# A change to a kernel

A Trainium2 kernel in raw Bass. Each change is traced through the code before it is run; then its result is given, and at the end why.

## The kernel

This version passes the check below. Parts that the changes do not touch are left out, as marked.

~~~python
import math
import concourse.bass as bass
from concourse import mybir
from contextlib import ExitStack
from dataclasses import dataclass
F32 = mybir.dt.float32
BF16 = mybir.dt.bfloat16
F32R = mybir.dt.float32r
I32 = mybir.dt.int32
ALU = mybir.AluOpType
ACT = mybir.ActivationFunctionType
AX = mybir.AxisListType
P = 128
# ... lines 14 to 33 left out
    def tile(self, half):
        return self.m + half * self.par
def step_at(n):
    return Step(n, n // 2, n % 2, (n // 2) % 2)
def graph_layers_kernel(nc, x, adj, ptr, Wq, bq, Wk, bk, Wv, bv, W, out):
    N, D = x.shape
    T = N // P
    HT = T // 2
    KD = D // P
    CH = 512
    BPC = CH // P
    NG = N // CH
    HALF = N // 2
    HC = HALF // CH
    NPTR = ptr.shape[0]
# ... lines 49 to 56 left out
    XW = D + 2
    HALFWAY = HT // 2
# ... lines 59 to 61 left out
    HALF_SCALE = 0.5 / float(D) ** 0.5
# ... lines 63 to 68 left out
    with ctx:
        def sb(name, shape, dt=F32):
            return ctx.enter_context(nc.sbuf_tensor(name, shape, dt))
        def sem(name):
            return ctx.enter_context(nc.semaphore(name))
# ... lines 74 to 77 left out
        w1 = sb("w1", [P, KD, D])
        bqk = sb("bqk", [P, 2, KD])
        junk = sb("junk", [P, 4, D], BF16)
        ident = sb("ident", [P, P])
        ident_b = sb("ident_b", [P, P], BF16)
        ones_b = sb("ones_b", [P, P], BF16)
        graph_col = sb("graph_col", [P, T])
# ... lines 85 to 87 left out
        ptr_f = sb("ptr_f", [P, NPTR])
        in_upper = sb("in_upper", [P, NPTR])
        below_end = sb("below_end", [P, NPTR])
        borders = sb("borders", [P, HT])
        border_hit = sb("border_hit", [P, HT])
        checks = sb("checks", [P, 4])
        fast = sb("fast", [P, 1], I32)
# ... lines 95 to 102 stand in the diff
        neg_top = sb("neg_top", [P, 2, 2])
        esum = sb("esum", [P, 2, 2, 2])
        tot = sb("tot", [P, 2])
# ... lines 106 to 112 left out
        v = [sb(f"v{i}", [P, T]) for i in range(9)]
        rec = sb("rec", [P, T])
        turn = sb("turn", [P, T])
# ... lines 116 to 121 stand in the diff
                             ("adjU", N * 4), ("small", 57 * P * 4)):
            region[name] = at
            at += -(-size_b // 32) * 32
        def place(name, shape, where, offset=0, dt=F32):
            return nc.alloc_sbuf_tensor_at(name, shape, dt, offset=region[where] + offset)
        values = place("values", [P, T, XW], "values")
# ... lines 128 to 134 stand in the diff
        def place_small(name, shape, dt=F32):
            words = 1
            for n in shape[1:]:
                words *= n
            first = next(small)
            for _ in range(-(-words // P) - 1):
                next(small)
            return place(name, shape, "small", first, dt)
        probT = place_small("probT", [P, 2, BPC, P])
        xt = place_small("xt", [P, 2, 2, D])
        x1 = place_small("x1", [P, 2, 2, XW])
        cent = place_small("cent", [P, 2, D])
# ... lines 147 to 153 stand in the diff
        far_part = place_small("far_part", [P, P])
        near_part = place_small("near_part", [P, P])
        q_low = place_small("q_low", [P, KD, P])
        stage_at = next(small)
        q_hi = place("q_hi", [P, KD, P], "small", stage_at, F32R)
        q_lo = place("q_lo", [P, KD, P], "small", stage_at + KD * P * 4, F32R)
        keysU_hi = place("keysU_hi", [P, KD, HALF], "keys", 0, F32R)
        keysU_lo = place("keysU_lo", [P, KD, HALF], "keys", KD * HALF * 4, F32R)
# ... lines 162 to 169 stand in the diff
        mask_c = place("mask_c", [P, CH], "scores")
        factor_c = place("factor_c", [P, CH], "scores", CH * 4)
        near_c = place("near_c", [P, CH], "scores", 2 * CH * 4)
        product = place("product", [P, T, XW], "low")
        X_hi = place("X_hi", [P, T, XW], "qx", 0, F32R)
# ... lines 175 to 185 left out
        qx_v = qx[:, :, :].rearrange("p (g j) c -> p g j c", j=BPC)
# ... lines 187 to 195 left out
        val_v = values[:, :, :].rearrange("p (g j) d -> p g j d", j=BPC)
        graph_t = graph_row[:, :].rearrange("p (t c) -> p t c", c=P)
        adjL_t = adjL[:, :, :].rearrange("p a (t c) -> p a t c", c=P)
        adjL_q = adjL[:, :, :].rearrange("p a (s f) -> p a s f", s=QD)
        first_adj = [adjL_q[:, 0], adj_1[:, :, :], adjL_q[:, 1], adj_3[:, :, :]]
        def psum(name, banks):
# ... lines 202 to 215 stand in the diff
        s_const = sem("vector_constants_ready")
        s_wt_ps = sem("weights_turned")
        s_wt_hi = sem("turned_weights_high_ready")
        s_wt = sem("turned_weights_ready")
        s_diag = sem("diag_ready")
        s_grow_ps = sem("graph_row_in_psum")
        s_grow = sem("graph_row_copied")
        s_fast = sem("path_chosen")
        s_var = sem("variance_ready")
        s_std = sem("deviation_ready")
        s_norm = sem("normalised")
        s_hT_ps = sem("h_turned")
        s_hT_hi = sem("hT_high_ready")
# ... lines 229 to 235 stand in the diff
        s_beside = sem("adj_upper_rest_in")
        s_adjL = [sem("adj_lower_in0"), sem("adj_lower_in1")]
        s_xt = [sem("x_pair_in0"), sem("x_pair_in1")]
# ... lines 239 to 241 left out
        s_qk_used = sem("scores_read")
        s_seen = sem("waits_carried_for_reduces")
        s_sync_seen = sem("waits_carried_for_addresses")
        s_maxU = sem("upper_maximum_ready")
        s_maxL = sem("lower_maximum_ready")
        s_expB = sem("upper_rest_exp_done")
        s_expU = sem("upper_exp_done")
# ... lines 249 to 268 left out
        g_qk_used = sem("general_scores_read")
# ... lines 270 to 296 left out
        def wait(eng, s, value):
            if not isinstance(value, int) or value > 0:
                eng.wait_ge(s, value)
# ... lines 300 to 326 left out
            return 16 * (s.n // 2 + 1) if isinstance(s.n, int) else s.n * 8 - 8 * s.par + 16
        block = ctx.enter_context(nc.Block())
        @block.sync
# ... lines 330 to 344 stand in the diff
            with sp.Fori(0, (NG - 2) // 2) as i:
                x_group(2 * i + 2, 0)
                x_group(2 * i + 3, 1)
            def x_pair(s):
                wait(sp, s_x1, 2 * s.n - 2)
                sp.dma_start(xt[:, s.par], x_halves[s.tile(HALFWAY)]).then_inc(s_xt[s.par], 16)
            def x1_store(s):
                sp.wait_ge(s_csq, s.n + 1)
                sp.dma_start(x1_halves[s.tile(HALFWAY)], x1[:, s.par]).then_inc(s_x1_out[s.par], 16)
# ... lines 354 to 362 left out
            def mean_adj(t, to, arrived):
                for a in (0, 2, 1, 3):
                    sp.dma_start(to[a * RB:(a + 1) * RB], adj_q[t, a]).then_inc(arrived, 16)
            sp.wait_ge(s_fast, 1)
            flag = sp.value_load(fast[0:1, 0:1], min_val=0, max_val=1)
            with sp.If(flag > 0):
                sp.dma_start(adjU[:, HALF:N], adj_t[HT][:, HALF:N]).then_inc(s_window, 16)
                sp.dma_start(adjU[:, 0:HALF], adj_t[HT][:, 0:HALF]).then_inc(s_beside, 16)
                sp.dma_start(adjL[:, 0], adj_t[0]).then_inc(s_adjL[0], 16)
                sp.wait_ge(s_v_ps, 2 * NG)
                def step(s):
                    nxt = s.plus(1)
                    if is_step(s, HT - 1):
# ... lines 376 to 379 left out
                        sp.wait_ge(s_qk_used, (HC + 1) * (HT - 1) + HC)
                        mean_adj(1, first_adj[1], d_adj_1)
                    else:
                        wait(sp, s_expL, s.n)
                        sp.dma_start(adjL[:, nxt.par], adj_t[nxt.tile(HALFWAY)]).then_inc(s_adjL[nxt.par], 16)
                        sp.wait_ge(s_qk_used, (HC + 1) * s.n + HC)
# ... lines 386 to 404 left out
            with sp.Else():
                sp.wait_ge(s_v_ps, 2 * NG)
                def pair(s):
                    x_pair(s)
                    for slot in range(2):
                        wait(sp, s_pT_ps, (2 * s.n + slot) * NG)
                        sp.dma_start(adjL[:, 0], adj_t[s.tile(HALFWAY) + HT * slot]).then_inc(g_adj, 16)
# ... lines 412 to 433 left out
            for g in range(NG):
                if g * BPC < FIRST_BATCH:
                    sp.wait_ge(s_out_first, g + 1)
                else:
                    sp.wait_ge(s_out, g + 1 - FIRST_BATCH // BPC)
                sp.dma_start(out_g[g], res[:, g * BPC:(g + 1) * BPC, 0:D]).then_inc(s_stored, 16)
            sp.wait_ge(s_stored, 16 * NG)
        @block.gpsimd
        def _(pool):
            pool.iota(row_no_i[:, :], pattern=[[P, T]], base=0, channel_multiplier=1).then_inc(s_rows, 1)
            pool.memset(ident[:, :], 0.0).then_inc(s_ident, 1)
            pool.memset(ones_b[:, :], 1.0).then_inc(s_ident, 1)
            pool.wait_ge(s_ident, 2)
            pool.affine_select(out=ident[:, :], in_=ident[:, :], compare_op=ALU.not_equal, fill=1.0, base=0,
                               pattern=[[-1, P]], channel_multiplier=1).then_inc(s_ident, 1)
            pool.memset(rec[:, :], 1.0)
            pool.memset(turn[:, :], 0.0)
# ... lines 451 to 457 stand in the diff
                always(pool)
                pool.tensor_copy(q_hi[:, :, :].rearrange("p k c -> p (k c)"), qx[:, t, 0:D])
                pool.drain()
                pool.tensor_tensor(q_lo[:, :, :].rearrange("p k c -> p (k c)"), qx[:, t, 0:D],
                                   q_hi[:, :, :].rearrange("p k c -> p (k c)").bitcast(F32), ALU.subtract)\
# ... lines 463 to 466 left out
            def points_whole(pieces):
                pool.wait_ge(s_scale, 1)
                for m, u in pieces:
# ... lines 470 to 475 left out
                    pool.tensor_tensor(X_lo[:, t, 0:D], product[:, t, 0:D], X_hi[:, t, 0:D].bitcast(F32),
                                       ALU.subtract).then_inc(s_early, 1)
# ... lines 478 to 486 left out
            with pool.If(flag > 0):
                def stage_pair(s):
                    wait(pool, s_qk, (HC + 1) * s.n)
                    stage(s.tile(HALFWAY) + HT)
                    stage_low(s.tile(HALFWAY))
                def mask_lower(s):
# ... lines 493 to 495 left out
                    pool.tensor_scalar(same[:, s.par, :], graph_t[:, low, :], graph_col[:, bass.ds(low, 1)], None,
                                       ALU.is_equal).then_inc(s_same, 1)
                    pool.drain()
                    wait(pool, s_maxL, s.n)
# ... lines 500 to 519 left out
                    if is_step(s, HT - 1):
                        points_whole(EARLY_PIECES[-4:])
# ... lines 522 to 528 stand in the diff
                def pair(s):
                    for slot in range(2):
                        wait(pool, g_qk, NG * (2 * s.n + slot))
                        stage(s.tile(HALFWAY) + HT * slot)
                        stage_low(s.tile(HALFWAY) + HT * slot)
                steps(pool, pair)
                points_whole(EARLY_PIECES)
                mean_part()
# ... lines 537 to 557 stand in the diff
                                            ident[:, :])
                last.then_inc(s_hT_ps, 1)
            def three(dst, a, b, a_cols, b_cols, k_first=True, k_last=True):
                for n, (i, j) in enumerate(((0, 0), (0, 1), (1, 0))):
# ... lines 562 to 608 stand in the diff
                wait(pe, s_mx, taken)
                for slot in range(2):
                    for k in range(KD):
                        last = pe.transpose(bank[b][:, (slot * KD + k) * P:(slot * KD + k + 1) * P],
                                            cent[:, slot, k * P:(k + 1) * P], ident[:, :])
# ... lines 614 to 623 left out
            def mean_chunk(t, par, q, n):
                if q == 0 and after(t, 3):
                    wait(pe, d_nom, t - 1)
# ... lines 627 to 717 left out
            with pe.Else():
                pe.wait_ge(s_v, 2 * NG)
                def pair(s):
                    for slot in range(2):
                        n = 2 * s.n + slot
                        pe.wait_ge(s_q, 2 * n + 2)
                        for c in range(NG):
                            wait(pe, g_qk_used, NG * n + c - 1)
# ... lines 726 to 736 left out
                        for c in range(NG):
                            wait(pe, s_pT, NG * n + c - 1)
# ... lines 739 to 743 left out
                            if c == 0:
                                wait(pe, s_x1, n - 1)
# ... lines 746 to 759 left out
                mean_part()
        @block.scalar
# ... lines 762 to 806 stand in the diff
                act.wait_ge(s_cT_ps, s.n + 1)
                act.copy(centT[:, s.mp].rearrange("p k u (h a) c -> p h a (k u) c", a=2)[:, :, s.par],
                         bank[b][:, :].rearrange("p (h n c) -> p h n c", h=2, c=RB)).then_inc(s_cT, 1)
            def cent_squares(s):
                act.wait_ge(s_cent, 2 * s.n + 2)
                always(act)
                for slot in range(2):
                    last = act.activation(junk[:, slot], cent[:, slot], ACT.Square,
                                          accum_out=x1[:, s.par, slot, D + 1:D + 2])
                last.then_inc(s_csq, 1)
            def product_out(s, b=7, to=product_slots):
# ... lines 818 to 821 left out
                for slot in range(2):
                    act.activation(junk[:, 2 + slot], bank[b][:, slot * D:(slot + 1) * D], ACT.Square,
                                   accum_out=sq2[:, kept + slot:kept + slot + 1])
                act.copy(to[:, two, s.m, 0:D], bank[b][:, :].rearrange("p (h d) -> p h d", h=2)).then_inc(s_mx, 1)
                act.drain()
                act.copy(msq_slots[:, two, s.m], sq2[:, kept:kept + 2]).then_inc(s_msq, 1)
            done = [0]
            def asked():
                done[0] += 1
                act.wait_ge(s_f, done[0])
# ... lines 832 to 835 left out
            def product_roots(batch):
                c = BATCH_COLS[batch]
                act.wait_ge(s_msq, 2 * BATCH_END[batch])
                act.activation(quarters(roots[:, 2])[c], msq_slots[c], ACT.Sqrt).then_inc(s_fa, 1)
            def points_high(m):
                for u in range(QD):
                    t = u * PAIRS + m
                    act.activation(X_hi[:, t, 0:D], product[:, t, 0:D], ACT.Copy, scale=v[8][:, t:t + 1]).then_inc(s_hi, 1)
            def point_logs(batch):
# ... lines 845 to 847 left out
                act.activation(quarters(v[5][:, :])[c], quarters(v[3][:, :])[c], ACT.Ln, scale=-1.0,
                               bias=ones[:, 0:1]).then_inc(s_fa, 1)
# ... lines 850 to 860 left out
            def mean_part():
# ... lines 862 to 931 left out
                for fn, src, dst in FINISH_FUNCTIONS:
                    function(fn, src, dst, mean_sq, slice(FIRST_BATCH, T))
            with act.If(flag > 0):
                def exp_upper_rest(s):
                    act.wait_ge(s_maxU, s.n + 1)
                    act.activation(adjU[:, 0:HALF], adjU[:, 0:HALF], ACT.Exp, scale=2.0 * FAR,
# ... lines 938 to 944 stand in the diff
                                   bias=neg_top[:, s.par, 0:1], accum_out=esum[:, s.par, 0, 1:2]).then_inc(s_own, 1)
                def exp_lower(s):
                    act.activation(adjL[:, s.par], adjL[:, s.par], ACT.Exp, scale=2.0 * FAR,
                                   bias=neg_top[:, s.par, 0:1], accum_out=esum[:, s.par, 0, 0:1]).then_inc(s_expL, 1)
                def step(s):
                    last_step = is_step(s, HT - 1)
                    for c in range(HC + 1):
# ... lines 952 to 962 left out
                        act.wait_ge(s_pT_ps, (HC + 1) * s.n + c + 1)
                        wait(act, s_pv, (HC + 1) * s.n + c - 1)
# ... lines 965 to 1004 left out
            with act.Else():
                def pair(s):
                    for slot in range(2):
                        n = 2 * s.n + slot
                        act.wait_ge(g_max, n + 1)
                        act.activation(adjL[:, 0, :], adjL[:, 0, :], ACT.Exp, scale=2.0, bias=neg_top[:, s.par, slot:slot + 1],
                                       accum_out=esum[:, s.par, slot, 0:1]).then_inc(g_exp, 1)
                        for c in range(NG):
                            act.wait_ge(s_pT_ps, NG * n + c + 1)
                            wait(act, s_pv, NG * n + c - 1)
# ... lines 1015 to 1023 left out
                act.copy(product[:, :, 0:D], qx[:, :, 0:D]).then_inc(g_moved, 1)
# ... lines 1025 to 1031 left out
                    adj_high(n)
                act.wait_ge(s_norms[1], 16 * QD * (PAIRS - BATCH_END[0]))
                norm_roots(1)
# ... lines 1035 to 1062 stand in the diff
                dve.memset(borders[:, i:i + 1], float((i + 1) * P))
            dve.wait_ge(s_rows, 1)
# ... lines 1065 to 1132 stand in the diff
                wait(dve, s_x1_out[s.par], 16 * s.m)
                dve.scalar_tensor_tensor(out=x1[:, s.par, slot, 0:D], in0=bank[b][:, 0:D], scalar=tot[:, slot:slot + 1],
                                         in1=xt[:, s.par, slot], op0=ALU.mult, op1=ALU.add).then_inc(s_x1, 1)
            def centre(s):
# ... lines 1137 to 1144 left out
                wait(dve, s_cT_ps, s.n)
                wait(dve, s_csq, s.n)
# ... lines 1147 to 1417 left out
            with dve.If(flag > 0):
                def scores_upper(s, between=None):
                    dve.wait_ge(s_window, 16 * s.n + 16)
                    wait(dve, s_pT_ps, (HC + 1) * (s.n - 2) + HC)
                    for c in range(HC):
                        if c >= 2 and between is not None:
                            between(c)
                        dve.wait_ge(s_qk, (HC + 1) * s.n + c + 1)
                        dve.sem_inc(s_seen, 1)
                        dve.tensor_tensor_reduce(out=scores[:, s.par, c * CH:(c + 1) * CH],
                                                 in0=adjU[:, HALF + c * CH:HALF + (c + 1) * CH],
                                                 in1=bank[1 + (s.par * (HC + 1) + c) % 2][:, :], scale=1.0,
                                                 scalar=-3.0e38, op0=ALU.add, op1=ALU.max,
                                                 accum_out=mx[:, c:c + 1]).then_inc(s_qk_used, 1)
                def scores_lower(s):
# ... lines 1433 to 1451 stand in the diff
                    dve.drain()
                    wait(dve, s_pT_ps, (HC + 1) * (s.n - 1))
                    dve.sem_inc(s_seen, 1)
                    dve.tensor_tensor_reduce(out=own[:, s.par, :], in0=far_part[:, :], in1=near_part[:, :], scale=1.0,
                                             scalar=-3.0e38, op0=ALU.add, op1=ALU.max, accum_out=top[:, :])
# ... lines 1457 to 1524 left out
            with dve.Else():
                def pair(s):
                    for slot in range(2):
                        n = 2 * s.n + slot
                        dve.wait_ge(g_adj, 16 * n + 16)
                        for c in range(NG):
                            cols = slice(c * CH, (c + 1) * CH)
                            dve.tensor_scalar(mask_c[:, :], graph_row[:, cols],
                                              graph_col[:, bass.ds(s.tile(HALFWAY) + HT * slot, 1)], None, ALU.is_equal)
# ... lines 1534 to 1540 stand in the diff
                            dve.tensor_tensor_reduce(out=adjL[:, 0, cols], in0=adjL[:, 0, cols], in1=near_c[:, :], scale=1.0,
                                                     scalar=-3.0e38, op0=ALU.add, op1=ALU.max, accum_out=mx[:, c:c + 1])
                            dve.drain()
                        dve.tensor_reduce(top[:, :], mx[:, 0:NG], AX.X, ALU.max)
                        dve.drain()
                        dve.tensor_scalar(neg_top[:, s.par, slot:slot + 1], top[:, :], -2.0, None, ALU.mult).then_inc(g_max, 1)
                        dve.wait_ge(g_exp, n + 1)
                        for c in range(NG):
                            cols = slice(c * CH, (c + 1) * CH)
                            dve.tensor_scalar(mask_c[:, :], graph_row[:, cols],
                                              graph_col[:, bass.ds(s.tile(HALFWAY) + HT * slot, 1)], None, ALU.is_equal)
# ... lines 1552 to 1589 left out
~~~

## The check

Each version is built for the chip and then run in the instruction-level simulator with its race detector on. The run must end, and the outputs must be finite and agree with the reference within bounds. A version can fail by a data race, a semaphore race, a deadlock, NaN or inf, wrong values, a read of memory that it has not written, or a refusal by the build. The simulator fills memory that was never written with NaN and refuses most reads of bytes that still belong to an earlier tile.

## Change 1, to the kernel above

~~~diff
--- before.py
+++ after.py
@@ -95,8 +95,8 @@
         ln_eps = sb("ln_eps", [P, 1])
         ones = sb("ones", [P, 1])
         bnst = sb("bnst", [P, BPC, 6])
-        mv = sb("mv", [P, BPC, 2])
-        rstd = sb("rstd", [P, BPC])
+        mv = sb("mv", [P, 2, BPC, 2])
+        rstd = sb("rstd", [P, 2, BPC])
         mx = sb("mx", [P, 8])
         top = sb("top", [P, 1])
         least = sb("least", [P, 1])
@@ -116,6 +116,8 @@
         sgn = sb("sgn", [P, 2, 2])
         size = sb("size", [P, 2, 2])
         norms_in = sb("norms_in", [P, T, 2])
+        bias_q, row_w = sgn[:, 0, :], size
+        up_bias = mx[:, HC:HC + 2]
         region, at = {}, -(-nc.sbuf_base // 32) * 32
         for name, size_b in (("keys", 2 * KD * HALF * 4), ("low", HT * XW * 4), ("values", T * XW * 4), ("qx", T * XW * 4),
                              ("graph", N * 2), ("adjL", 2 * N * 4), ("scores", 2 * HALF * 4),
@@ -128,7 +130,7 @@
         qx = place("qx", [P, T, XW], "qx")
         graph_row = place("graph_row", [P, N], "graph", dt=BF16)
         xin = place("xin", [P, 2, BPC, D], "adjL", N * 4)
-        w_raw = place("w_raw", [P, 3, KD, D], "scores")
+        w_raw = place("w_raw", [P, 3, KD, D], "keys")
         counts = place("counts", [P, T, NPTR], "adjU")
         border_eq = place("border_eq", [P, HT, NPTR], "adjL")
         small = iter(range(0, 57 * P * 4, P * 4))
@@ -147,7 +149,7 @@
         centT_at = next(small)
         small = iter(range(centT_at + 2 * KD * QD * P * 4, 57 * P * 4, P * 4))
         centT = place("centT", [P, 2, KD, QD, QD, RB], "small", centT_at)
-        bv_row = place("bv_row", [P, 2, D], "small", centT_at)
+        bv_row = place("bv_row", [P, XW], "small", centT_at)
         diag = place("diag", [P, 2, CH], "small", centT_at + 2 * D * 4, BF16)
         own = place_small("own", [P, 2, P])
         same = place_small("same", [P, 2, P])
@@ -162,8 +164,8 @@
         keysL = place("keysL", [P, HT, XW], "low")
         hT_hi = place("hT_hi", [P, 2, KD, CH], "scores", 0, F32R)
         hT_lo = place("hT_lo", [P, 2, KD, CH], "scores", 2 * KD * CH * 4, F32R)
-        wT_hi = place("wT_hi", [P, 3, KD, D], "adjL", N * 4 + 2 * BPC * D * 4, F32R)
-        wT_lo = place("wT_lo", [P, 3, KD, D], "small", 0, F32R)
+        wT_hi = place("wT_hi", [P, 2, KD, XW], "adjL", N * 4 + 2 * BPC * D * 4, F32R)
+        wT_lo = place("wT_lo", [P, 2, KD, XW], "small", 0, F32R)
         adjL = place("adjL", [P, 2, N], "adjL")
         adjU = place("adjU", [P, N], "adjU")
         scores = place("scores", [P, 2, HALF], "scores")
@@ -202,14 +204,24 @@
             return ctx.enter_context(nc.psum_tensor(name, [P, banks * CH], F32))
         bank0, bank12, bank34, bank5, bank67 = (
             psum(name, n) for name, n in (("bank0", 1), ("bank12", 2), ("bank34", 2), ("bank5", 1), ("bank67", 2)))
+        value_banks = [a[:, :].rearrange("p (j c) -> p j c", j=2)[:, :, 0:XW] for a in (bank34, bank67)]
         bank = [bank0[:, :], bank12[:, 0:CH], bank12[:, CH:2 * CH], bank34[:, 0:CH], bank34[:, CH:2 * CH],
                 bank5[:, :], bank67[:, 0:CH], bank67[:, CH:2 * CH]]
         turned = [bank12[:, :], turned_1[:, :], bank34[:, :], turned_3[:, :]]
         mean_bank = [bank[5], bank[0]]
         first_mean_bank = [bank[5], bank[6], bank[7], bank[0]]
         s_ptr = sem("ptr_in")
-        s_w = sem("weights_in")
-        s_small = sem("biases_and_last_weights_in")
+        s_wqk = sem("weights_of_queries_and_keys_in")
+        s_wv = sem("weights_of_values_in")
+        s_bias = sem("biases_of_queries_and_keys_in")
+        s_bv = sem("bias_of_values_in")
+        s_w1 = sem("last_weights_in")
+        s_wide = sem("query_bias_spread")
+        s_fold_ps = sem("folded_weights_in_psum")
+        s_rest_ps = sem("folded_biases_in_psum")
+        s_col = sem("graph_numbers_ready")
+        s_rstd = sem("reciprocal_deviation_ready")
+        s_kl = sem("lower_keys_ready")
         s_xin = [sem("x_group_in0"), sem("x_group_in1")]
         s_ident = sem("ident_ready")
         s_rows = sem("row_numbers_ready")
@@ -229,7 +241,6 @@
         s_hT = sem("hT_ready")
         s_kq_ps = sem("keys_queries_in_psum")
         s_kq = sem("keys_queries_copied")
-        s_key_lo = sem("upper_keys_low_ready")
         s_v_ps = sem("values_in_psum")
         s_v = sem("values_copied")
         s_window = sem("adj_upper_window_in")
@@ -330,15 +341,15 @@
         def _(sp):
             sp.dma_start(ptr_i[:, :], ptr.rearrange("(a k) -> a k", a=1).partition_broadcast(P)).then_inc(s_ptr, 16)
             sp.dma_start(xin[:, 0], x_g[0]).then_inc(s_xin[0], 16)
-            for n, w in enumerate((Wq, Wk, Wv)):
-                sp.dma_start(w_raw[:, n], w.rearrange("(h p) d -> p h d", p=P)).then_inc(s_w, 16)
+            sp.dma_start(w_raw[:, 0], Wq.rearrange("(h p) d -> p h d", p=P)).then_inc(s_wqk, 16)
+            sp.dma_start(w_raw[:, 1], Wk.rearrange("(h p) d -> p h d", p=P)).then_inc(s_wqk, 16)
+            sp.dma_start(w_raw[:, 2], Wv.rearrange("(h p) d -> p h d", p=P)).then_inc(s_wv, 16)
             with nc.allow_non_contiguous_dma(reason="biases, one column each"):
-                sp.dma_start(bqk[:, 0], bq.rearrange("(h p) -> p h", p=P)).then_inc(s_small, 16)
-                sp.dma_start(bqk[:, 1], bk.rearrange("(h p) -> p h", p=P)).then_inc(s_small, 16)
-            for j in range(2):
-                sp.dma_start(bv_row[:, j], bv.rearrange("(a d) -> a d", a=1).partition_broadcast(P)).then_inc(s_small, 16)
-            sp.dma_start(w1[:, :, :], W.rearrange("(k p) d -> p k d", p=P)).then_inc(s_small, 16)
+                sp.dma_start(bqk[:, 0], bq.rearrange("(h p) -> p h", p=P)).then_inc(s_bias, 16)
+                sp.dma_start(bqk[:, 1], bk.rearrange("(h p) -> p h", p=P)).then_inc(s_bias, 16)
+            sp.dma_start(bv_row[:, 0:D], bv.rearrange("(a d) -> a d", a=1).partition_broadcast(P)).then_inc(s_bv, 16)
             sp.dma_start(xin[:, 1], x_g[1]).then_inc(s_xin[1], 16)
+            sp.dma_start(w1[:, :, :], W.rearrange("(k p) d -> p k d", p=P)).then_inc(s_w1, 16)
             def x_group(g, par):
                 sp.wait_ge(s_hT_ps, g - 1)
                 sp.dma_start(xin[:, par], x_g[g]).then_inc(s_xin[par], 16)
@@ -451,7 +462,30 @@
             pool.drain()
             pool.tensor_copy(X_hi[:, :, D + 1], rec[:, :])
             pool.tensor_copy(X_lo[:, :, D + 1], turn[:, :])
-            pool.wait_ge(s_kq, 2 * KD * NG // 2 + KD)
+            def normalise(g):
+                par = g % 2
+                pool.wait_ge(s_rstd, g + 1)
+                for j in range(BPC):
+                    last = pool.tensor_scalar(xin[:, par, j, :], xin[:, par, j, :], mv[:, par, j, 0:1],
+                                              rstd[:, par, j:j + 1], ALU.subtract, ALU.mult)
+                last.then_inc(s_norm, 1)
+            def diagonal(g):
+                pool.wait_ge(s_col, 1)
+                wait(pool, s_grow_ps, g - 1)
+                for j in range(BPC):
+                    t = g * BPC + j
+                    last = pool.tensor_scalar(diag[:, g % 2, j * P:(j + 1) * P], ident_b[:, :],
+                                              graph_col[:, t:t + 1], None, ALU.mult)
+                last.then_inc(s_diag, 1)
+            normalise(0)
+            normalise(1)
+            diagonal(0)
+            for g in range(NG):
+                if g < NG - 2:
+                    normalise(g + 2)
+                if g < NG - 1:
+                    diagonal(g + 1)
+            pool.wait_ge(s_kq, KD * (NG // 2 + 1))
             pool.wait_ge(s_fast, 1)
             flag = pool.value_load(fast[0:1, 0:1], min_val=0, max_val=1)
             def stage(t):
@@ -522,7 +556,7 @@
                 stage_pair(step_at(0))
                 pool.wait_ge(s_grow, NG)
                 mask_lower(step_at(0))
-                pool.wait_ge(s_kq, 2 * KD * NG)
+                pool.wait_ge(s_kq, KD * NG)
                 steps(pool, step)
                 mean_part()
             with pool.Else():
@@ -537,21 +571,41 @@
         @block.tensor
         def _(pe):
             pe.wait_ge(s_ident, 3)
-            pe.wait_ge(s_w, 16 * 3)
-            for n in range(3):
+            pe.wait_ge(s_wqk, 16 * 2)
+            for k in range(KD):
                 for h in range(KD):
-                    for k in range(KD):
-                        last = pe.transpose(bank[2 + n][:, k * D + h * P:k * D + (h + 1) * P],
-                                            w_raw[:, n, h, k * P:(k + 1) * P], ident[:, :])
-                last.then_inc(s_wt_ps, 1)
+                    last = pe.matmul(bank[2][:, k * D:(k + 1) * D], w_raw[:, 0, h, k * P:(k + 1) * P], w_raw[:, 1, h, :],
+                                     start=(h == 0), stop=(h == KD - 1))
+            last.then_inc(s_fold_ps, 1)
+            pe.wait_ge(s_wv, 16)
+            for h in range(KD):
+                for k in range(KD):
+                    last = pe.transpose(bank[3][:, k * D + h * P:k * D + (h + 1) * P],
+                                        w_raw[:, 2, h, k * P:(k + 1) * P], ident[:, :])
+            last.then_inc(s_wt_ps, 1)
+            def folded_biases():
+                pe.wait_ge(s_wide, 1)
+                for k in range(KD):
+                    for h in range(KD):
+                        pe.matmul(bank[4][:, k:k + 1], w_raw[:, 1, h, k * P:(k + 1) * P], bqk[:, 0, h:h + 1],
+                                  start=(h == 0), stop=(h == KD - 1))
+                for k in range(KD):
+                    for h in range(KD):
+                        pe.matmul(bank[4][:, KD + k:KD + k + 1], w_raw[:, 0, h, k * P:(k + 1) * P], bqk[:, 1, h:h + 1],
+                                  start=(h == 0), stop=(h == KD - 1))
+                for h, wide in enumerate((near_part, far_part)):
+                    last = pe.matmul(bank[4][:, 2 * KD:2 * KD + 1], wide[:, :], bqk[:, 1, h:h + 1], start=(h == 0),
+                                     stop=(h == KD - 1))
+                last.then_inc(s_rest_ps, 1)
             def graph_numbers(g):
                 pe.wait_ge(s_diag, g + 1)
-                pe.wait_ge(s_kq, 4 * g + 1)
+                pe.wait_ge(s_kq, KD * g + 1)
                 pe.matmul(bank[2][:, :], ones_b[:, :], diag[:, g % 2, :], start=True, stop=True)\
                   .then_inc(s_grow_ps, 1)
             def turn_h(g, par):
                 pe.wait_ge(s_norm, g + 1)
                 wait(pe, s_hT, KD * g)
+                wait(pe, s_kl, KD * min(g, NG // 2))
                 for k in range(KD):
                     for j in range(BPC):
                         last = pe.transpose(bank[k][:, j * P:(j + 1) * P], xin[:, par, j, k * P:(k + 1) * P],
@@ -562,47 +616,49 @@
                     last = pe.matmul(dst, a[i][a_cols], b[j][b_cols], start=(k_first and n == 0),
                                      stop=(k_last and n == 2))
                 return last
-            hT_parts, wT_parts = (hT_hi, hT_lo), (wT_hi, wT_lo)
+            wT_parts = (wT_hi, wT_lo)
             every = slice(None)
+            q_parts, keysU_parts = (q_hi, q_lo), (keysU_hi, keysU_lo)
             def project(g, par):
+                gu = g - NG // 2
+                if gu < 0:
+                    parts, h_cols = (hT_hi, hT_lo), lambda k, a, b: (every, par, k, slice(a, b))
+                else:
+                    parts, h_cols = keysU_parts, lambda k, a, b: (every, k, slice(gu * CH + a, gu * CH + b))
                 pe.wait_ge(s_hT, KD * (g + 1))
-                for w in range(2):
-                    for h in range(KD):
-                        i = w * KD + h
-                        wait(pe, s_kq, 4 * g + i - 3)
-                        if i == 0:
-                            wait(pe, s_grow, g)
-                        if w == 1 and g > NG // 2:
-                            pe.wait_ge(s_key_lo, KD * (g - NG // 2 - 1) + h + 1)
-                        for k in range(KD):
-                            last = three(bank[2 + i][:, :], wT_parts, hT_parts,
-                                         (every, w, k, slice(h * P, (h + 1) * P)), (every, par, k, every),
-                                         k == 0, k == KD - 1)
-                        last.then_inc(s_kq_ps, 1)
-                if g < NG - 1:
-                    turn_h(g + 1, 1 - par)
+                for h in range(KD):
+                    wait(pe, s_kq, KD * (g - 1) + h + 1)
+                    if h == 0:
+                        pe.wait_ge(s_wt, 1)
+                        wait(pe, s_grow, g)
+                    for k in range(KD):
+                        last = three(bank[(2, 5)[h]][:, :], wT_parts, parts, (every, 0, k, slice(h * P, (h + 1) * P)),
+                                     h_cols(k, 0, CH), k == 0, k == KD - 1)
+                    last.then_inc(s_kq_ps, 1)
+                    if h == 0 and g < NG - 1:
+                        turn_h(g + 1, 1 - par)
+                pe.wait_ge(s_wt, 3)
                 for b in range(2):
                     if b == 1:
                         graph_numbers(g)
                     wait(pe, s_v, 2 * g + b - 1)
                     for j in range(2):
                         for k in range(KD):
-                            last = three(bank[6 + b][:, j * D:(j + 1) * D], hT_parts, wT_parts,
-                                         (every, par, k, slice((2 * b + j) * P, (2 * b + j + 1) * P)),
-                                         (every, 2, k, every), k == 0, k == KD - 1)
+                            last = three(value_banks[b][:, j, :], parts, wT_parts,
+                                         h_cols(k, (2 * b + j) * P, (2 * b + j + 1) * P),
+                                         (every, 1, k, every), k == 0, k == KD - 1)
                     last.then_inc(s_v_ps, 1)
             turn_h(0, 0)
-            pe.wait_ge(s_wt, 3)
+            folded_biases()
             for g in range(NG - 1):
                 project(g, g % 2)
             pe.wait_ge(s_fast, 1)
             flag = pe.value_load(fast[0:1, 0:1], min_val=0, max_val=1)
             project(NG - 1, (NG - 1) % 2)
             pe.wait_ge(s_grow, NG)
-            pe.wait_ge(s_kq, 4 * NG)
-            pe.wait_ge(s_key_lo, KD * NG // 2)
-            pe.wait_ge(s_small, 16 * 5)
-            q_parts, keysU_parts = (q_hi, q_lo), (keysU_hi, keysU_lo)
+            pe.wait_ge(s_kq, KD * NG)
+            pe.wait_ge(s_kl, KD * NG // 2)
+            pe.wait_ge(s_w1, 16)
             def turn_cent(s, taken, b=7):
                 pe.wait_ge(s_cent, 2 * s.n + 2)
                 wait(pe, s_cT, s.n)
@@ -762,45 +818,43 @@
         def _(act):
             def deviation(g):
                 act.wait_ge(s_var, g + 1)
-                act.activation(rstd[:, :], mv[:, :, 1], ACT.Sqrt, bias=ln_eps[:, 0:1]).then_inc(s_std, 1)
+                act.activation(rstd[:, g % 2], mv[:, g % 2, :, 1], ACT.Sqrt, bias=ln_eps[:, 0:1]).then_inc(s_std, 1)
             def relu_h(g, par):
                 act.wait_ge(s_hT_ps, g + 1)
-                wait(act, s_v_ps, 2 * g - 2)
+                gu = g - NG // 2
+                if gu < 0:
+                    wait(act, s_v_ps, 2 * g - 2)
                 for k in range(KD):
-                    act.activation(hT_hi[:, par, k, :], bank[k][:, :], ACT.Relu).then_inc(s_hT_hi, 1)
-            def keys_queries(g):
-                for w in range(2):
-                    for h in range(KD):
-                        act.wait_ge(s_kq_ps, 4 * g + w * KD + h + 1)
-                        src = bank[2 + w * KD + h][:, :]
-                        gu = g - NG // 2
-                        if w == 0:
-                            ins = act.activation(qx_v[:, g, :, h * P:(h + 1) * P],
-                                                 src.rearrange("p (j c) -> p j c", j=BPC), ACT.Identity,
-                                                 bias=bqk[:, 0, h:h + 1], scale=HALF_SCALE)
-                        elif gu < 0:
-                            ins = act.activation(keysL[:, g * BPC:(g + 1) * BPC, h * P:(h + 1) * P],
-                                                 src.rearrange("p (j c) -> p j c", j=BPC), ACT.Identity,
-                                                 bias=bqk[:, 1, h:h + 1])
-                        else:
-                            ins = act.activation(keysU_hi[:, h, gu * CH:(gu + 1) * CH], src, ACT.Identity,
-                                                 bias=bqk[:, 1, h:h + 1])
-                        ins.then_inc(s_kq, 1)
+                    to = hT_hi[:, par, k, :] if gu < 0 else keysU_hi[:, k, gu * CH:(gu + 1) * CH]
+                    act.activation(to, bank[k][:, :], ACT.Relu).then_inc(s_hT_hi, 1)
+            def keys_lower(g):
+                for k in range(KD):
+                    act.activation(keysL[:, g * BPC:(g + 1) * BPC, k * P:(k + 1) * P],
+                                   bank[k][:, :].rearrange("p (j c) -> p j c", j=BPC), ACT.Relu).then_inc(s_kl, 1)
+            def queries(g, h):
+                act.wait_ge(s_kq_ps, KD * g + h + 1)
+                act.activation(qx_v[:, g, :, h * P:(h + 1) * P], bank[(2, 5)[h]][:, :].rearrange("p (j c) -> p j c", j=BPC),
+                               ACT.Identity, bias=bias_q[:, h:h + 1], scale=HALF_SCALE).then_inc(s_kq, 1)
             def project(g, par):
-                if 0 < g < NG - 1:
-                    deviation(g + 1)
-                keys_queries(g)
+                queries(g, 0)
                 if g < NG - 1:
                     relu_h(g + 1, 1 - par)
+                if g < NG - 2:
+                    deviation(g + 2)
+                queries(g, 1)
+                if g + 1 < NG // 2:
+                    keys_lower(g + 1)
                 act.wait_ge(s_grow_ps, g + 1)
                 act.copy(graph_row[:, g * CH:(g + 1) * CH], bank[2][:, :]).then_inc(s_grow, 1)
             deviation(0)
-            for n in range(3):
-                act.wait_ge(s_wt_ps, n + 1)
-                act.copy(wT_hi[:, n].rearrange("p k d -> p (k d)"), bank[2 + n][:, :]).then_inc(s_wt_hi, 1)
+            act.wait_ge(s_fold_ps, 1)
+            act.copy(wT_hi[:, 0, :, 0:D], bank[2][:, :].rearrange("p (k d) -> p k d", k=KD)).then_inc(s_wt_hi, 1)
             relu_h(0, 0)
+            deviation(1)
+            act.wait_ge(s_wt_ps, 1)
+            act.copy(wT_hi[:, 1, :, 0:D], bank[3][:, :].rearrange("p (k d) -> p k d", k=KD)).then_inc(s_wt_hi, 1)
+            keys_lower(0)
             act.wait_ge(s_const, 1)
-            deviation(1)
             for g in range(NG):
                 project(g, g % 2)
             def cent_copy(s, b=7):
@@ -938,7 +992,7 @@
                                    bias=neg_top[:, s.par, 1:2], accum_out=esum[:, s.par, 1, 0:1]).then_inc(s_expB, 1)
                 def exp_upper(s):
                     act.activation(scores[:, s.par, :], scores[:, s.par, :], ACT.Exp, scale=2.0,
-                                   bias=neg_top[:, s.par, 1:2], accum_out=esum[:, s.par, 1, 1:2]).then_inc(s_expU, 1)
+                                   bias=up_bias[:, s.par:s.par + 1], accum_out=esum[:, s.par, 1, 1:2]).then_inc(s_expU, 1)
                 def exp_own(s):
                     act.wait_ge(s_maxL, s.n + 1)
                     act.activation(own[:, s.par, :], own[:, s.par, :], ACT.Exp, scale=2.0,
@@ -1035,28 +1089,48 @@
                 mean_part()
         @block.vector
         def _(dve):
-            def statistics(g, par):
+            def statistics(g):
+                par = g % 2
                 dve.wait_ge(s_xin[par], 16 * (g // 2 + 1))
                 for j in range(BPC):
                     dve.bn_stats(bnst[:, j, :], xin[:, par, j, :])
+                wait(dve, s_norm, g - 1)
                 dve.drain()
                 for j in range(BPC):
-                    last = dve.bn_aggr(mv[:, j, :], bnst[:, j, :])
+                    last = dve.bn_aggr(mv[:, par, j, :], bnst[:, j, :])
                 last.then_inc(s_var, 1)
-            def normalise(g, par):
+            def inverse(g):
                 dve.wait_ge(s_std, g + 1)
-                dve.reciprocal(rstd[:, :], rstd[:, :])
-                dve.drain()
-                for j in range(BPC):
-                    last = dve.tensor_scalar(xin[:, par, j, :], xin[:, par, j, :], mv[:, j, 0:1], rstd[:, j:j + 1],
-                                             ALU.subtract, ALU.mult)
-                last.then_inc(s_norm, 1)
+                dve.reciprocal(rstd[:, g % 2], rstd[:, g % 2]).then_inc(s_rstd, 1)
             def low_h(g, par):
+                gu = g - NG // 2
                 for k in range(KD):
                     dve.wait_ge(s_hT_hi, KD * g + k + 1)
-                    dve.scalar_tensor_tensor(out=hT_lo[:, par, k, :], in0=bank[k][:, :], scalar=0.0,
-                                             in1=hT_hi[:, par, k, :].bitcast(F32), op0=ALU.max,
+                    if gu < 0:
+                        to, hi = hT_lo[:, par, k, :], hT_hi[:, par, k, :]
+                    else:
+                        to, hi = keysU_lo[:, k, gu * CH:(gu + 1) * CH], keysU_hi[:, k, gu * CH:(gu + 1) * CH]
+                    dve.scalar_tensor_tensor(out=to, in0=bank[k][:, :], scalar=0.0, in1=hi.bitcast(F32), op0=ALU.max,
                                              op1=ALU.subtract).then_inc(s_hT, 1)
+            def weights_low(n):
+                dve.wait_ge(s_wt_hi, n + 1)
+                dve.tensor_tensor(wT_lo[:, n, :, 0:D], bank[2 + n][:, :].rearrange("p (k d) -> p k d", k=KD),
+                                  wT_hi[:, n, :, 0:D].bitcast(F32), ALU.subtract).then_inc(s_wt, 1)
+            def graph_borders():
+                dve.tensor_tensor(border_eq[:, :, :], borders[:, :].unsqueeze(2).to_broadcast([P, HT, NPTR]),
+                                  ptr_f[:, :].unsqueeze(1).to_broadcast([P, HT, NPTR]), ALU.is_equal)
+                dve.tensor_scalar(in_upper[:, :], ptr_f[:, :], float(HALF), None, ALU.is_gt)
+                dve.tensor_scalar(below_end[:, :], ptr_f[:, :], float(N), None, ALU.is_lt)
+                dve.drain()
+                dve.tensor_reduce(border_hit[:, :], border_eq[:, :, :], AX.X, ALU.max)
+                dve.tensor_tensor(in_upper[:, :], in_upper[:, :], below_end[:, :], ALU.mult)
+                dve.drain()
+                dve.tensor_reduce(checks[:, 0:1], border_hit[:, :], AX.X, ALU.add)
+                dve.tensor_reduce(checks[:, 1:2], in_upper[:, :], AX.X, ALU.add)
+                dve.drain()
+                dve.tensor_tensor(checks[:, 2:3], checks[:, 0:1], checks[:, 1:2], ALU.subtract)
+                dve.drain()
+                dve.tensor_scalar(fast[:, :], checks[:, 2:3], float(HT), None, ALU.is_ge).then_inc(s_fast, 1)
             dve.memset(ln_eps[:, :], LN_EPS)
             dve.memset(ones[:, :], 1.0)
             for i in range(HT):
@@ -1065,68 +1139,51 @@
             dve.tensor_copy(row_no[:, :], row_no_i[:, :])
             dve.wait_ge(s_ident, 3)
             dve.tensor_copy(ident_b[:, :], ident[:, :])
-            dve.drain()
-            statistics(0, 0)
-            normalise(0, 0)
-            for n in range(3):
-                dve.wait_ge(s_wt_hi, n + 1)
-                dve.tensor_tensor(wT_lo[:, n].rearrange("p k d -> p (k d)"), bank[2 + n][:, :],
-                                  wT_hi[:, n].rearrange("p k d -> p (k d)").bitcast(F32), ALU.subtract)\
-                   .then_inc(s_wt, 1)
-            low_h(0, 0)
-            dve.wait_ge(s_small, 16 * 5)
-            dve.tensor_scalar(bqk[:, 0], bqk[:, 0], HALF_SCALE, None, ALU.mult).then_inc(s_const, 1)
-            statistics(1, 1)
-            normalise(1, 1)
             dve.wait_ge(s_ptr, 16)
             dve.tensor_copy(ptr_f[:, :], ptr_i[:, :])
             dve.drain()
             dve.tensor_tensor(counts[:, :, :], row_no[:, :].unsqueeze(2).to_broadcast([P, T, NPTR]),
                               ptr_f[:, :].unsqueeze(1).to_broadcast([P, T, NPTR]), ALU.is_ge)
+            statistics(0)
+            inverse(0)
+            dve.tensor_reduce(graph_col[:, :], counts[:, :, :], AX.X, ALU.add).then_inc(s_col, 1)
+            dve.wait_ge(s_bias, 16 * 2)
+            for h, wide in enumerate((near_part, far_part)):
+                last = dve.tensor_scalar(wide[:, :], ones_b[:, :], bqk[:, 0, h:h + 1], None, ALU.mult)
+            last.then_inc(s_wide, 1)
+            weights_low(0)
+            statistics(1)
+            low_h(0, 0)
+            inverse(1)
+            dve.wait_ge(s_rest_ps, 1)
+            dve.tensor_scalar(bias_q[:, :], bank[4][:, 0:KD], HALF_SCALE, None, ALU.mult).then_inc(s_const, 1)
+            dve.tensor_scalar(row_w[:, :, :], bank[4][:, KD:2 * KD].unsqueeze(2).to_broadcast([P, KD, 2]), HALF_SCALE, None,
+                              ALU.mult)
+            dve.tensor_scalar(bv_row[:, D:XW], bank[4][:, 2 * KD:2 * KD + 1].to_broadcast([P, 2]), HALF_SCALE, None, ALU.mult)
+            weights_low(1)
             dve.drain()
-            dve.tensor_reduce(graph_col[:, :], counts[:, :, :], AX.X, ALU.add)
-            dve.tensor_tensor(border_eq[:, :, :], borders[:, :].unsqueeze(2).to_broadcast([P, HT, NPTR]),
-                              ptr_f[:, :].unsqueeze(1).to_broadcast([P, HT, NPTR]), ALU.is_equal)
-            dve.tensor_scalar(in_upper[:, :], ptr_f[:, :], float(HALF), None, ALU.is_gt)
-            dve.tensor_scalar(below_end[:, :], ptr_f[:, :], float(N), None, ALU.is_lt)
+            dve.tensor_copy(wT_hi[:, 1, :, D:XW], row_w[:, :, :])
             dve.drain()
-            dve.tensor_reduce(border_hit[:, :], border_eq[:, :, :], AX.X, ALU.max)
-            dve.tensor_tensor(in_upper[:, :], in_upper[:, :], below_end[:, :], ALU.mult)
-            dve.drain()
-            dve.tensor_reduce(checks[:, 0:1], border_hit[:, :], AX.X, ALU.add)
-            dve.tensor_reduce(checks[:, 1:2], in_upper[:, :], AX.X, ALU.add)
-            dve.drain()
-            dve.tensor_tensor(checks[:, 2:3], checks[:, 0:1], checks[:, 1:2], ALU.subtract)
-            dve.drain()
-            dve.tensor_scalar(fast[:, :], checks[:, 2:3], float(HT), None, ALU.is_ge).then_inc(s_fast, 1)
-            def diagonal(g):
-                wait(dve, s_grow_ps, g - 1)
-                for j in range(BPC):
-                    t = g * BPC + j
-                    last = dve.tensor_scalar(diag[:, g % 2, j * P:(j + 1) * P], ident_b[:, :],
-                                             graph_col[:, t:t + 1], None, ALU.mult)
-                last.then_inc(s_diag, 1)
+            dve.tensor_tensor(wT_lo[:, 1, :, D:XW], row_w[:, :, :], wT_hi[:, 1, :, D:XW].bitcast(F32), ALU.subtract)\
+               .then_inc(s_wt, 1)
+            dve.wait_ge(s_bv, 16)
             def project(g, par):
-                diagonal(g)
-                if 0 < g < NG - 1:
-                    statistics(g + 1, 1 - par)
-                    normalise(g + 1, 1 - par)
-                gu = g - NG // 2
-                if gu >= 0:
-                    for h in range(KD):
-                        dve.wait_ge(s_kq, 4 * g + KD + h + 1)
-                        dve.scalar_tensor_tensor(out=keysU_lo[:, h, gu * CH:(gu + 1) * CH], in0=bank[2 + KD + h][:, :],
-                                                 scalar=bqk[:, 1, h:h + 1],
-                                                 in1=keysU_hi[:, h, gu * CH:(gu + 1) * CH].bitcast(F32),
-                                                 op0=ALU.add, op1=ALU.subtract).then_inc(s_key_lo, 1)
+                if g < NG - 2:
+                    statistics(g + 2)
                 if g < NG - 1:
                     low_h(g + 1, 1 - par)
+                if g < NG - 2:
+                    inverse(g + 2)
                 for b in range(2):
                     dve.wait_ge(s_v_ps, 2 * g + b + 1)
-                    dve.tensor_tensor(val_v[:, g, 2 * b:2 * b + 2, 0:D], bank[6 + b][:, :].rearrange("p (j d) -> p j d", j=2),
-                                      bv_row[:, :, :], ALU.add).then_inc(s_v, 1)
+                    dve.tensor_tensor(val_v[:, g, 2 * b:2 * b + 2, :], value_banks[b],
+                                      bv_row[:, :].unsqueeze(1).to_broadcast([P, 2, XW]), ALU.add).then_inc(s_v, 1)
+                if g == 1:
+                    graph_borders()
             for g in range(NG):
                 project(g, g % 2)
+            def row_part(t):
+                return values[:, bass.ds(t, 1), D]
             def attend(groups, s, slot, b):
                 dve.wait_ge(s_pv, groups)
                 dve.wait_ge(s_xt[s.par], turns(s))
@@ -1433,19 +1490,25 @@
                     dve.drain()
                     dve.wait_ge(s_same, s.n + 1)
                     dve.wait_ge(s_qk, (HC + 1) * s.n + HC + 1)
-                    dve.tensor_tensor(near_part[:, :], same[:, s.par, :], bank[1 + (s.par * (HC + 1) + HC) % 2][:, 0:P],
-                                      ALU.mult).then_inc(s_qk_used, 1)
-                def maximum(par, slot, done):
+                    dve.scalar_tensor_tensor(out=near_part[:, :], in0=bank[1 + (s.par * (HC + 1) + HC) % 2][:, 0:P],
+                                             scalar=row_part(s.tile(HALFWAY)), in1=same[:, s.par, :], op0=ALU.add,
+                                             op1=ALU.mult).then_inc(s_qk_used, 1)
+                def maximum(par, slot, done, row=None):
                     dve.drain()
                     dve.scalar_tensor_tensor(out=top[:, :], in0=least[:, :], scalar=FAR, in1=top[:, :],
                                              op0=ALU.mult, op1=ALU.max)
                     dve.drain()
+                    if row is not None:
+                        dve.tensor_scalar(up_bias[:, par:par + 1], top[:, :], row, -2.0, ALU.subtract, ALU.mult)
                     dve.tensor_scalar(neg_top[:, par, slot:slot + 1], top[:, :], -2.0, None, ALU.mult).then_inc(done, 1)
                 def maximum_upper(s):
                     dve.wait_ge(s_beside, 16 * s.n + 16)
                     dve.tensor_reduce(least[:, :], adjU[:, 0:HALF], AX.X, ALU.min)
                     dve.tensor_reduce(top[:, :], mx[:, 0:HC], AX.X, ALU.max)
-                    maximum(s.par, 1, s_maxU)
+                    row = row_part(s.tile(HALFWAY) + HT)
+                    dve.drain()
+                    dve.tensor_scalar(top[:, :], top[:, :], row, None, ALU.add)
+                    maximum(s.par, 1, s_maxU, row)
                 def maximum_lower(s):
                     dve.wait_ge(s_adjL[s.par], turns(s))
                     dve.wait_ge(s_pushed, s.n + 1)
@@ -1534,7 +1597,9 @@
                             dve.drain()
                             dve.tensor_scalar(factor_c[:, :], mask_c[:, :], 1.0 - FAR, FAR, ALU.mult, ALU.add)
                             dve.wait_ge(g_qk, NG * n + c + 1)
-                            dve.tensor_tensor(near_c[:, :], mask_c[:, :], bank[1 + c % 2][:, :], ALU.mult).then_inc(g_qk_used, 1)
+                            dve.scalar_tensor_tensor(out=near_c[:, :], in0=bank[1 + c % 2][:, :],
+                                                     scalar=row_part(s.tile(HALFWAY) + HT * slot), in1=mask_c[:, :],
+                                                     op0=ALU.add, op1=ALU.mult).then_inc(g_qk_used, 1)
                             dve.drain()
                             dve.tensor_tensor(adjL[:, 0, cols], adjL[:, 0, cols], factor_c[:, :], ALU.mult)
                             dve.drain()
~~~

### Trace

1. Hunks in order.
- `mv`, `rstd` gain a parity axis.
- Aliases: `bias_q`=`sgn[:, 0, :]`, `row_w`=`size`, `up_bias`=`mx[:, HC:HC + 2]`.
- `w_raw` moves from "scores" to "keys".
- `bv_row` becomes [P, XW].
- `wT_hi`, `wT_lo` become [P, 2, KD, XW], F32R.
- `value_banks`: two banks each, XW columns; new semaphores; `s_key_lo` removed.
- Sync: weights and biases get separate semaphores.
- Pool: takes `normalise` and `diagonal`; `s_kq` waits recounted.
- PE: folds Wq^T Wk into bank 2, turns Wv into bank 3, `folded_biases` into bank 4; `project` uses banks 2, 5 and `value_banks`.
- ACT: `relu_h` writes keys directly, `keys_lower`, `queries`; `exp_upper` uses `up_bias`.
- DVE: `inverse`, `weights_low`, bias folding, `row_part` added to scores.

2. Sizes. The fold writes `bank[2][:, k * D:(k + 1) * D]`, read back as `k=KD` over 512 columns, so KD·D=512: KD=2, D=256, XW=258, BPC=4. The old `4 * NG` matches 2·KD·NG. N is not printed; `mx` has 8 columns and `mx[:, 0:NG]` is read, so NG≤8; N=4096, NG=8, HC=4 is used below. `up_bias`=`mx[:, 4:6]`, outside `mx[:, 0:HC]`.

3. Space. `wT_hi`: 16384+8192=24576 plus 2·2·258·4=4128 gives 28704, inside 32768 of "adjL". `wT_lo`: 4128 bytes from 0 of "small"; `probT` takes 4096, so the last 32 bytes fall on `xt`. The old size was 6144, and `xt` loads sit behind `sp.wait_ge(s_v_ps, 2 * NG)`, which follows the last `wT_lo` read. `bv_row`: 1032 bytes, `diag` starts at +2048. `w_raw`: 6144 bytes of "keys".

4. Does `w_raw` meet `keysU_hi`? `relu_h(4)` first writes it, after `s_hT_ps`≥5; that increment comes from PE transposes issued after every `w_raw` reader, and matmuls complete in program order (the Trainium skill, "TensorE: Matmul & The Clock Gate"). Ordered.

5. Start-up waits, any cycle? DVE `statistics(0)` → ACT `deviation(0)` → `inverse(0)` (`s_rstd`=1) → pool `normalise(0)` → PE `turn_h(0, 0)`. PE then waits `s_wide`; DVE gives it right after `s_col`, needing only `s_bias`=32. `weights_low(0)` needs `s_wt_hi`=1, from ACT after `s_fold_ps`. `low_h(0, 0)` needs `relu_h(0, 0)`; `inverse(1)` needs `deviation(1)`, whose `s_var`=2 comes from `statistics(1)`, earlier on DVE. `weights_low(1)` needs `s_wt_hi`=2, given before ACT's `s_const` wait. Every wait is reachable.

6. Steady loop. PE `project(0)` h=0 waits `s_hT`≥2, `s_wt`≥1; `turn_h(1)` waits `s_norm`≥2, `s_kl`≥2 (`keys_lower(0)`). b=1: `graph_numbers(0)` waits `s_diag`≥1; pool reaches `diagonal(0)` after `normalise(1)`. Pool `normalise(2)` needs `inverse(2)` ← `deviation(2)` ← `statistics(2)` ← `s_xin[0]`=32 ← `s_hT_ps`≥1. DVE runs `inverse(2)` before waiting `s_v_ps`≥1; ACT runs `deviation(2)` after `relu_h(1)`, before its `s_grow_ps` wait. Middle trip g=3: `turn_h(4)` waits `s_kl`≥8; `keys_lower` runs for 0..3, total 8, the last in ACT `project(2)`. Final: `s_kq`=16=KD·NG, `s_kl`≥8. Pool's `KD * (NG // 2 + 1)`=10: queries(4,1) follows `keys_lower(3)`. Counts agree.

7. Banks 0, 1. Readers: ACT `relu_h`, DVE `low_h`, ACT `keys_lower`. `low_h(g)` k waits `s_hT_hi`≥2g+k+1, so it follows `relu_h` of that bank. Does ACT `keys_lower(g)` read bank k while DVE `low_h(g)` reads it? The skill's "PSUM — Partial Sum Buffer" counts ScalarE read with VectorE read on one bank as a collision. For g≥1, `keys_lower(g)` follows `queries(g-1, 1)`, which waits `s_kq_ps`≥2g, produced by PE `project(g-1)` h=1. PE waited there only `s_hT`≥2g, that is `low_h(g-1)`, and `turn_h(g)` waits `s_hT`≥2g too. `low_h(g)` raises `s_hT` to 2g+1, 2g+2, and nothing on ACT's path waits for those. For g=0: ACT runs `relu_h(0,0)`, `deviation(1)` (waits `s_var`≥2, issued before `low_h(0, 0)`), a copy of bank 3, then `keys_lower(0)` with no wait. DVE goes from `statistics(1)` straight to `low_h(0, 0)`. Both engines are released by the same point and read banks 0 and 1, all 128 partitions, with no semaphore between them. On the chip this is a bank collision; the check lists a PSUM bank conflict among data races. Whether the detector counts a read against a read, the Trainium skill does not say.

8. Banks 3, 4. `value_banks[0]` j=0 is bank 3, j=1 bank 4. The first write follows `s_wt`≥3, incremented by DVE after `weights_low(1)` and after drains behind its bank 4 reads; ACT's bank 3 copy precedes through `s_wt_hi`=2. Later trips wait `s_v`≥2g-1. ACT's bank 3 copy beside PE writes of bank 4: different banks. In `folded_biases` each one-column group finishes before the next `start`, so cleared bits harm nothing.

9. Banks 2, 5. `project(0)` h=0 waits `s_wt`≥1, the DVE read of the fold. Later `s_grow`≥g covers the `graph_row` copy; h=1 waits `s_kq`≥2g for bank 5. `graph_numbers` waits `s_kq`≥2g+1. Ordered.

10. `mv`, `rstd`, `bnst`. `statistics(g)` waits `s_norm`≥g-1 before `bn_aggr`, covering pool's reads of that parity; `deviation(g)` follows through `s_var`. `bn_stats` of g+1 overwrites `bnst` after `bn_aggr` of g; a covering DVE wait lies between on every trip, `inverse(g)` on `s_std`, downstream of `s_var`. `xin` reload waits `s_hT_ps`, downstream of `s_norm`. `counts` is written before the drain inside `statistics(0)` and read after. `ln_eps` and `ident_b` precede that drain too. `border_eq` lies in `adjL[:, 0]`, loaded only after `s_fast`.

11. First writes. `values[:, :, D]` is written by the XW-wide add; `bv_row[:, D:XW]` is written before two drains; `wT_hi[:, 1, :, D:XW]` before `s_wt`=3; `wT_hi[:, 0]` is read only in columns 0..255. `near_part`, `far_part` are read by PE before `s_rest_ps`. Later users of `sgn` and `size`, and any of `values[:, :, D:]` beyond `row_part`, are in lines left out.

12. Operands. The bias matmuls are fp32 with one output column; value matmuls F32R with 258 columns, inside one bank. Pool `tensor_scalar` touches SBUF only. `row_part` indexes `bass.ds(t, 1)` with an integer column, giving [P, 1]; the address is register-held inside loops, and the Trainium skill does not say whether this form is refused. Each DVE instruction has one PSUM input.

13. Values. Score = h M h^T + (Wk^T bq)·h_j + h_i·(Wq^T bk) + bq·bk. `lhsT`=M[k, cols h] yields M^T h; `bias_q`=Wk^T bq; the row term and constant come through column D. `up_bias`=-2(top-row), matching the scores without the row term. `exp_upper(s)` reads `up_bias[par]`, rewritten at s+2 beside `neg_top`; the covering waits are in lines left out.

14. Weighing. Counts, space and algebra close. The one open place shown by printed lines is step 7: `keys_lower(g)` on ACT and `low_h(g)` on DVE read banks 0 and 1 unordered, first at g=0, where both start from `s_var`=2. It is met early in the run and on every trip 0..3, though it depends on the detector counting two readers. A refusal of `row_part` is only possible, not shown. The forecast is a PSUM bank conflict reported as a data race.

Verdict before the run: it fails with a data race (chance of passing: 38 in 100).

### Result

The version failed with a data race.

~~~text
PsumBankConflict: PSUM bank conflict (core 0): DVE READ(bank0) and the earlier Activation READ(bank0) both use PSUM bank 0, partitions 0-31, and nothing orders them: the earlier instruction is Activation instruction #7 and engine DVE is only synchronized with Activation instructions through #3.
Prior Instruction I-9918 : ACT Activation out=[dt.float32@keysL_72_set:[[4128, 128], [258, 4], [1, 128]]] in=[dt.float32@bank0_set:[[512, 128], [1, 512]], 0, 1, 0] func=ActivationFunctionType.Relu  update:S[lower_keys_ready]++1
Current Instruction I-12430 : DVE TensorScalarPtr wait:S[hT_high_ready]>=1 out=[dt.float32r@hT_lo_74_set:[[2048, 128], [1, 512]]] in=[dt.float32@bank0_set:[[512, 128], [1, 512]], 0, dt.float32@hT_hi_73_set:[[2048, 128], [1, 512]]] op0=AluOpType.max reverse0=False op1=AluOpType.subtract reverse1=False apply_transpose=False is_tensor_scalar_addr=False is_scalar_tensor_tensor=True is_tensor_tensor_scan=False negate_second_output=False  update:S[hT_ready]++1
~~~

## Trying a fix

Step 7 found this fault. The prior line, Activation instruction #7, is `keys_lower(0)` reading bank 0; the current line is `low_h(0, 0)` at k=0, whose wait on `hT_high_ready` reaches Activation only through #3. ACT must wait for DVE's read of each bank.

~~~diff
--- before.py
+++ after.py
@@ -830,4 +830,5 @@
             def keys_lower(g):
                 for k in range(KD):
+                    act.wait_ge(s_hT, KD * g + k + 1)
                     act.activation(keysL[:, g * BPC:(g + 1) * BPC, k * P:(k + 1) * P],
                                    bank[k][:, :].rearrange("p (j c) -> p j c", j=BPC), ACT.Relu).then_inc(s_kl, 1)
~~~

`low_h(g)` raises `s_hT` to `KD * g + k + 1` only after reading bank k, so the new wait orders both banks on trips 0 to 3. It closes no cycle: `low_h(g)` needs `relu_h(g)`, earlier on ACT, and `statistics(g + 1)`, whose inputs precede `turn_h(g + 1)`. All increments of `s_hT` come from DVE in order. The remaining risk is a hidden fault in the unprinted users of `values`, `size` or `up_bias`. Chance of passing: 77 in 100.

The patched version read memory that it had not written, or went out of bounds.

~~~text
RuntimeError: Attempt to read data for sbuf tensor X_lo_85 (id: 91) accessed memory that's potentially conflicting with
  - values_49 (line 128, 
~~~

### A second try, on top of the first

The first fault is gone; one it hid now shows. A read of `X_lo_85` meets bytes written as `values_49`; the message is cut after that. `X_lo` is likely laid over `values` with the same rows of `XW` columns. Pool fills `X_lo[:, :, D + 1]` from `turn` once, before `normalise(0)`. The old DVE add wrote columns `0:D` of `val_v` and spared it. The change writes all `XW`=D+2, so column D+1 is overwritten after pool's copy. `row_part` needs column D alone. A repair must leave column D+1 to `X_lo`; ending the add at D+1 does so. `queries` and `keys_lower` write only columns below D, so `X_hi[:, :, D + 1]` in `qx` is safe.

~~~diff
--- before.py
+++ after.py
@@ -1178,6 +1178,6 @@
                 for b in range(2):
                     dve.wait_ge(s_v_ps, 2 * g + b + 1)
-                    dve.tensor_tensor(val_v[:, g, 2 * b:2 * b + 2, :], value_banks[b],
-                                      bv_row[:, :].unsqueeze(1).to_broadcast([P, 2, XW]), ALU.add).then_inc(s_v, 1)
+                    dve.tensor_tensor(val_v[:, g, 2 * b:2 * b + 2, 0:D + 1], value_banks[b][:, :, 0:D + 1],
+                                      bv_row[:, 0:D + 1].unsqueeze(1).to_broadcast([P, 2, D + 1]), ALU.add).then_inc(s_v, 1)
                 if g == 1:
                     graph_borders()
~~~

The add now writes columns 0 to D, so pool's column D+1 survives, and `row_part` still finds column D. PE still writes 258 columns, keeping an even width; the spare one goes unread. The counts of `s_v` do not change. The risk is column D of `X_lo`: if a left-out line fills it late, as is likely, the bytes pass on properly. Ordering of the left-out reuse of `values` could still fail. Chance of passing: 82 in 100.

The patched version passed the check.

The run confirms both edits together; it was a simulator run, none on a chip. Each fault is cured: `s_hT` orders the two readers, and the narrower add leaves column D+1 alone. No run tested the second edit alone. That `X_lo` lies over `values` was a guess at left-out lines, borne out by the message and the pass. The message is cut before it names a column; that column D+1 was the one at fault rests on the pass, since the second edit takes away the write of that column alone. The overlap of `keys_lower(g)` with `low_h(g)` on one bank is given up; column D+1 of `bv_row` goes unread.

## Why change 1 failed

The deciding rule stands in the message and in the Trainium skill, "PSUM — Partial Sum Buffer": two engines must not use one bank × quadrant at once, reads against reads included. Before the change, `relu_h` and `low_h` were the printed readers of banks 0 and 1 in this phase, ordered by `s_hT_hi`. `keys_lower` added a second ScalarE read, which that semaphore does not cover.

A chip would be harmed where the reads overlap: the skill reports `PSUM_COLLISION` and wrong data for colliding readers.

The second fault has its own rule: where two tensors share bytes, a column filled early through one name lasts only while nothing writes it through the other. The old add's `0:D` kept to that. This is a matter of values as well as of the check: the overwritten column would hold a bias term in place of what pool copied from `turn`.

The trace in hindsight. Step 7 decided it, naming `keys_lower(0)` against `low_h(0, 0)` on banks 0 and 1. The first result settles the doubt of steps 7 and 14: the detector counts a read against a read. The build accepted `row_part`, which closes step 12.

Step 11 holds in that the add writes `values[:, :, D]`, but it did not ask what else the wider add touches. It left the later users of `values[:, :, D:]` open, and the second fault lay there: the printed line `pool.tensor_copy(X_lo[:, :, D + 1], turn[:, :])` fills a column early, while the line that places `X_lo` is left out. Step 14's "Counts, space and algebra close" therefore went too far on space. Steps 2 and 13 rested on an assumed N=4096 and on left-out waits.

To carry over. When a change adds a further ScalarE or VectorE reader of a PSUM bank, list every engine that reads or writes that bank on the trip and check that semaphores order each pair of accesses on different engines that share a quadrant. A wait on the first ScalarE read does not cover a later one. When a change widens a write, check each added column against every tensor placed over the same bytes, above all one filled early.
